# A change to a kernel

A Trainium2 kernel in raw Bass. Each change is traced through the code before it is run; then its result is given, and at the end why.

## The kernel

This version passes the check below. Parts that the changes do not touch are left out, as marked.

~~~python
from contextlib import ExitStack
from math import factorial
import concourse.bass as bass
from concourse import mybir
ALU = mybir.AluOpType
ACT = mybir.ActivationFunctionType
F32 = mybir.dt.float32
F16 = mybir.dt.float16
BF16 = mybir.dt.bfloat16
AX = mybir.AxisListType.X
ds = bass.ds
P = 128
LN_EPS = 1e-5
FFN_EPS = 1e-12
M_MIN = 1.00000095367431640625
HS = 16.0
WS = 64.0
MASKED = -1e30
def sandwich(nc, x, w_all, b_all, wout, bout, thr, log_k, qk_scale, wr, w1, b1, wo, bo, gamma, beta, out):
    N, C = x.shape
    H = log_k.shape[1]
    D = C // H
    NE, _, FI = w1.shape
    NP_ = w_all.shape[1]
    NT = N // P
    TB = 2
    NB = NT // TB
    FC = FI // P
    QI, KI, VI, II, AI = 0, C, 2 * C, 3 * C, 3 * C + 1
    G4 = 4
    NG = NT // G4
    CH = 1024
# ... lines 33 to 38 left out
    YW = H // 2 * (D + 1)
# ... lines 40 to 48 left out
    with ctx:
# ... lines 50 to 53 left out
        def sem(name):
            return ctx.enter_context(nc.semaphore(name))
        xin = sb("xin", [P, NT, C])
        yatt = xin
        big = sb("big", [P, NT * NP_])
        proj = big[:, :].rearrange("p (t n) -> p t n", n=NP_)
        oma = proj[:, :, AI:AI + H]
        acf = sb("acf", [P, NT, H])
        spk = sb("spk", [P, NT])
        gfac = sb("gfac", [P, NT, 2, H])
        tmt = sb("tmt", [P, NT, 2, H])
# ... lines 65 to 75 left out
        rin = sb("rin", [P, TB * H])
# ... lines 77 to 80 left out
        sc1 = sb("sc1", [P, 4])
        st6 = sb("st6", [P, NT, 6])
        mu = sb("mu", [P, NT])
        var = sb("var", [P, NT])
        tmp = sb("tmp", [P, 2, NT])
        nmr = sb("nmr", [P, NT])
# ... lines 87 to 89 left out
        sq = zaf[:, 0:nvec * D].rearrange("p (v d) -> p v d", d=D)
        s7 = zbf[:, 0:nvec]
        nrm = zbf[:, nvec:2 * nvec]
        mk = zbf[:, 2 * nvec:3 * nvec]
        xn = zaf[:, nvec * D:nvec * D + 2 * G4 * C].rearrange("p (u t n) -> p u t n", u=2, t=G4)
        xnt = zbf[:, 3 * nvec:3 * nvec + 2 * G4 * C].rearrange("p (u n) -> p u n", u=2)
        acc = zbf[:, 5 * nvec:6 * nvec]
        sig = zaf[:, nvec * D + 2 * G4 * C:nvec * D + 2 * G4 * C + NT * (H + 1)].rearrange("p (t n) -> p t n", n=H + 1)
        o = nvec * D + 2 * G4 * C + NT * (H + 1)
        wall = zaf[:, o:o + NP_]
        ball = zaf[:, o + NP_:o + 2 * NP_]
# ... lines 101 to 106 stand in the diff
        o += FC * C
        wouts = big[:, o:o + C]
        o += C
        wrs = big[:, o:o + NE]
# ... lines 111 to 123 left out
        w1h = big[:, o:o + NE * FI // 2].bitcast(F16).rearrange("p (e f) -> p e f", e=NE)
        o += NE * FI // 2
        b16 = big[0:LO + NE, o:o + FI // 2].bitcast(F16)
        o += FI // 2
        ht16 = big[:, o:o + 2 * GT].bitcast(F16).rearrange("p (u s n) -> p u s n", u=2, s=2)
# ... lines 129 to 136 stand in the diff
        br = zaf[:, NT * C:2 * NT * C].rearrange("p (t n) -> p t n", n=C)
        hln = zaf[:, 2 * NT * C:3 * NT * C].rearrange("p (t n) -> p t n", n=C)
        ycp = zbf[:, 0:2 * GC].rearrange("p (u n) -> p u n", u=2)
        ytr = zbf[:, 2 * GC:4 * GC].rearrange("p (u n) -> p u n", u=2)
        hs = ycp
# ... lines 142 to 153 left out
        rank = zbf[:, 4 * GC + 256:4 * GC + 256 + NE]
        score = [ps(f"score{n}", [P, CH]) for n in range(2)]
        tra = [ps(f"tra{n}", [P, 512]) for n in range(2)]
        bld = ps("bld", [P, 8 * P], F16)
# ... lines 158 to 164 stand in the diff
        stat_ok = sem("stat_ok")
        root_ok = sem("root_ok")
        rstd_ok = sem("rstd_ok")
        xn_ok = sem("xn_ok")
        xnt_ps = sem("xnt_ps")
        xnt_ok = sem("xnt_ok")
        proj_ps = sem("proj_ps")
        proj_ok = sem("proj_ok")
        dve_a = sem("dve_a")
        act_a = sem("act_a")
        act_p = sem("act_p")
        fac_ok = sem("fac_ok")
# ... lines 177 to 200 left out
        xc_in = sem("xc_in")
        c_tr = sem("c_tr")
        c_ev = sem("c_ev")
        c_pj = sem("c_pj")
        ao_ok = sem("ao_ok")
# ... lines 206 to 208 left out
        h_tr = sem("h_tr")
# ... lines 210 to 224 left out
        hs_ok = sem("hs_ok")
        hln_ok = sem("hln_ok")
        tm_ps = sem("tm_ps")
        stat_c = sem("stat_c")
        root_c = sem("root_c")
        rstd_c = sem("rstd_c")
        nrm_ok = sem("nrm_ok")
        bn_ok = sem("bn_ok")
        dve_b = sem("dve_b")
        x1_ok = sem("x1_ok")
# ... lines 235 to 238 left out
        h16_ok = sem("h16_ok")
        oh_zero = sem("oh_zero")
        ln_step = sem("ln_step")
        stat_g = sem("stat_g")
# ... lines 243 to 248 stand in the diff
        EUC, HYP = 0, 1
# ... lines 250 to 261 stand in the diff
            sp.dma_start(wrs, wr).then_inc(wc_in, 16)
            sp.dma_start(w1s, w1.rearrange("e p f -> p e f")).then_inc(wc_in, 16)
            sp.dma_start(wos, wo.rearrange("(k p) n -> p k n", p=P)).then_inc(wc_in, 16)
            sp.dma_start(b1s[0:NE, :], b1).then_inc(wc_in, 16)
            sp.dma_start(b1s[LO:LO + NE, :], b1).then_inc(wc_in, 16)
            sp.dma_start(bos, bo.broadcast_to([P, C])).then_inc(wc_in, 16)
            sp.dma_start(gams, gamma.broadcast_to([P, C])).then_inc(wc_in, 16)
            sp.dma_start(bets, beta.broadcast_to([P, C])).then_inc(wc_in, 16)
            sp.wait_ge(t_ps, NB * HALVES)
            sp.dma_start(x1, xv).then_inc(xc_in, 16)
            ov = out.rearrange("(t p) n -> p t n", p=P)
            with sp.Fori(0, NG) as n:
                sp.wait_ge(fin_ok, n + 1)
                sp.dma_start(ov[:, ds(n * G4, G4), :], x1[:, ds(n * G4, G4), :]).then_inc(out_ok, 16)
            sp.wait_ge(out_ok, 16 * NG)
        def reuse(eng, signal, count):
            if not (isinstance(count, int) and count <= 0):
                eng.wait_ge(signal, count)
        def groups(eng, group):
            group(0, 0)
            group(1, 1)
            with eng.Fori(1, NG // 2) as i:
                group(i * 2, 0)
                group(i * 2 + 1, 1)
        def expert_groups(eng, group):
            group(0, 0)
            group(1, 1)
            with eng.Fori(1, NG // 2 - 1) as i:
                group(i * 2, 0)
                group(i * 2 + 1, 1)
            group(NG - 2, 0)
            group(NG - 1, 1, last=True)
# ... lines 294 to 308 left out
        def _(pool):
# ... lines 310 to 323 left out
            def tokens(b):
# ... lines 325 to 346 left out
                for t in range(TB):
                    for side in range(2):
                        src = vec[:, t, 2 * side:2 * side + 2, :, :].rearrange("p a h d -> p (a h) d")
                        src = src.unsqueeze(2).broadcast_to([P, 2 * H, 2, D])
                        dst = stk[:, t, 2 * side:2 * side + 2, :, :, :].rearrange("p a h s d -> p (a h) s d")
# ... lines 352 to 360 left out
                high, low, src = views[-1]
# ... lines 362 to 364 left out
            def factors(b, par, first):
                if not first:
                    pool.wait_ge(x_ok, (b - 1) * NC_)
                nc.gpsimd.tensor_copy(acb[:, par, :].rearrange("p (t h) -> p t h", h=H),
                                      acf[:, ds(b * TB, TB), :]).then_inc(v_ok, 1)
# ... lines 370 to 377 left out
            def subtract(b, par, c):
                tt = CHUNKS[c][0]
                pool.wait_ge(sc_ok, b * NC_ + c + 1)
                pool.sem_inc(seen)
                for h, col, width in heads_of(c):
                    v = za[:, par, c, col:col + width]
                    last = nc.gpsimd.tensor_scalar(v, v, -1.0, mxs[:, par, tt * H + h:tt * H + h + 1],
                                                   ALU.mult, ALU.add)
                last.then_inc(sub_ok, 1)
            def add_roots(s, par, c):
# ... lines 388 to 393 stand in the diff
                    tokens(s + 1)
                for c in range(NC_):
                    if has_prev:
                        subtract(s - 1, 1 - par, c)
# ... lines 398 to 404 left out
            def scaled_halves(w, high, low, k0):
                nc.gpsimd.tensor_scalar(w, w, WS, 0.0, ALU.mult, ALU.add).then_inc(w16_step, 1)
                pool.wait_ge(w16_step, k0 + 1)
                nc.gpsimd.tensor_scalar(high, w, 1.0, 0.0, ALU.mult, ALU.add).then_inc(w16_step, 1)
# ... lines 409 to 415 left out
            nc.gpsimd.tensor_scalar(b16[0:NE, :], b1s[0:NE, :], WS, 0.0, ALU.mult, ALU.add).then_inc(w16_ok, 1)
            scaled_halves(b1s[LO:LO + NE, :], b_low, b_low, 3).then_inc(w16_ok, 1)
            pool.wait_ge(w16_ok, 3)
            def group2(n, u):
                pool.wait_ge(hs_ok, n + 1)
                nc.gpsimd.tensor_copy(hln[:, ds(n * G4, G4), :],
                                      hs[:, u, :].rearrange("p (t n) -> p t n", n=C)).then_inc(hln_ok, 1)
            groups(pool, group2)
        @block.tensor
# ... lines 425 to 443 stand in the diff
                for g in range(4):
                    for t in range(TB):
                        src = stk[:, t, 2 * side + kind, 4 * g:4 * g + 4, :, :].rearrange("p h s d -> p (h s d)")
                        last = nc.tensor.transpose(bld[:, (g * TB + t) * P:(g * TB + t + 1) * P], src, ident16[:, :])
# ... lines 448 to 494 left out
            def attend(b, par, c):
# ... lines 496 to 499 left out
                for j in range(2):
# ... lines 501 to 503 left out
                    for g in quads:
                        h = 4 * g + rows[j]
                        half, place = divmod(h, H // 2)
# ... lines 507 to 594 left out
            pe.wait_ge(proj_ok, NT)
# ... lines 596 to 601 left out
            attend(NB - 1, 1, 4)
            turn(NB - 1, 1, 5)
            attend(NB - 1, 1, 5)
            pe.wait_ge(y_ok, NB - 1)
# ... lines 606 to 624 stand in the diff
                    pe.wait_ge(hs_ok, n + 1)
                    reuse(pe, oht_ok, n)
                    for k in range(G4):
                        last = nc.tensor.transpose(bldf[:, k * P:(k + 1) * P], hs[:, u, k * P:(k + 1) * P],
                                                   ident[:, :])
                    last.then_inc(h_tr, 1)
                elif part == 1:
                    pe.wait_ge(h_ev, n + 1)
                    for k in range(G4):
                        last = nc.tensor.matmul(bldf[:, k * NE:(k + 1) * NE], hts[:, u, k * P:(k + 1) * P], wrs,
                                                start=True, stop=True)
                    last.then_inc(lg_ps, 1)
                else:
                    pe.wait_ge(oh_ok, n + 1)
                    pe.sem_inc(seen)
                    for k in range(G4):
                        last = nc.tensor.transpose(bldf[0:OW, k * P:(k + 1) * P], oh[:, u, k, :], ident[:, :])
                    last.then_inc(oh_tr, 1)
# ... lines 643 to 683 left out
            def expert_group(n, u, last=False):
                up(n, u, last)
                down(n)
                if not last:
                    biases(n + 1, 1 - u)
# ... lines 689 to 695 left out
        @block.scalar
        def _(act):
            act.wait_ge(dve_a, 1)
            nc.scalar.activation(curv[:, 1, :], curv[:, 0, :], ACT.Exp).then_inc(act_a, 1)
# ... lines 700 to 726 stand in the diff
                                     ACT.Copy).then_inc(opd_ok, 1)
            def log(s, par, c):
                if c < ZV:
                    act.wait_ge(z_ok, s * ZV + c + 1)
# ... lines 731 to 733 left out
            def exps(b, c):
                for j in range(2):
# ... lines 736 to 738 left out
                    nc.scalar.activation(pt[:, k % 4, :], tra[j][:, :], ACT.Exp, scale=-1.0).then_inc(exp_ok, 1)
# ... lines 740 to 743 left out
            def step(s, par, has_prev=True, has_two=True, work=True, build=True):
                if work:
                    for c in range(NC_):
# ... lines 747 to 749 left out
                        nc.scalar.activation(za[:, par, c, :], zb[:, c, :], ACT.Sqrt,
                                             scale=0.5 / (HS * HS)).then_inc(s1_ok, 1)
                        act.wait_ge(s1_ok, s * NC_ + c + 1)
                        nc.scalar.activation(zb[:, c, :], zb[:, c, :], ACT.Sqrt, bias=1.0,
                                             scale=0.5 / (HS * HS)).then_inc(s_ok, 1)
# ... lines 755 to 764 left out
                for c in range(NC_):
# ... lines 766 to 770 left out
                        evac(1 - par, HYP, 1, 4 * s + 5)
                    if has_prev and c < 5:
                        exps(s - 1, c)
                    if has_two and c == 0:
# ... lines 775 to 808 stand in the diff
                nc.scalar.activation(oht[:, u, :], bldf[0:OW, :], ACT.Copy).then_inc(oht_ok, 1)
            def gelu(n):
                reuse(act, dn_ps, n)
                for f in range(FC):
                    act.wait_ge(pre_ps, n * FC + f + 1)
                    nc.scalar.activation(gel[:, f, :], [score[0][:, 0:512], score[0][:, 512:1024], score[1][:, 0:512],
                                                        score[1][:, 512:1024]][f], ACT.Gelu,
                                         scale=1.0 / WS).then_inc(gel_ok, 1)
            def polish(n):
                for half in range(2):
                    act.wait_ge(stat_g, n * 2 + half + 1)
                    nc.scalar.activation(gnmr, gvar, ACT.Sqrt).then_inc(root_g, 1)
                    act.wait_ge(rstd_g, n * 2 + half + 1)
                    act.sem_inc(seen)
                    for k in range(G4):
                        v = br[:, ds(n * G4 + k, 1), :].rearrange("p a n -> p (a n)")
                        last = nc.scalar.activation(v, v, ACT.Identity, scale=gvar[:, k:k + 1], bias=gnmr[:, k:k + 1])
# ... lines 826 to 841 stand in the diff
            with act.Fori(1, NG // 2 - 1) as i:
                expert_group(i * 2, 0)
                expert_group(i * 2 + 1, 1)
            expert_group(NG - 2, 0, feeds=False)
# ... lines 846 to 848 left out
        def _(dve):
            V = nc.vector
            count_a = [0]
            def link(ins):
                count_a[0] += 1
                ins.then_inc(dve_a, 1)
                dve.wait_ge(dve_a, count_a[0])
            count_c = [0]
            def link_c(ins):
# ... lines 858 to 860 left out
            def moments(eps, chain, stats=(st6, mu, var, tmp[:, 0, :], tmp[:, 1, :])):
                st, m, v, t0, t1 = stats
                chain(V.tensor_tensor(m[:, :], st[:, :, 1], st[:, :, 4], ALU.add))
                chain(V.tensor_tensor(t0, st[:, :, 1], st[:, :, 4], ALU.subtract))
                chain(V.tensor_tensor(t1, st[:, :, 2], st[:, :, 5], ALU.add))
                chain(V.tensor_scalar(m[:, :], m[:, :], 0.5, None, ALU.mult))
                chain(V.scalar_tensor_tensor(t0, t0, 0.25, t0, ALU.mult, ALU.mult))
                chain(V.scalar_tensor_tensor(t0, t1, 1.0 / C, t0, ALU.mult, ALU.add))
                return V.tensor_scalar(v[:, :], t0, eps, None, ALU.add)
            def inverses(chain, stats=(mu, var, nmr)):
                m, v, r = stats
                chain(V.reciprocal(v[:, :], r[:, :]))
                return V.scalar_tensor_tensor(r[:, :], m[:, :], -1.0, v[:, :], ALU.mult, ALU.mult)
# ... lines 874 to 877 left out
            link(V.tensor_scalar(curv[:, 3, :], curv[:, 3, :], 1e-30, None, ALU.add))
            link(V.reciprocal(curv[:, 3, :], curv[:, 3, :]))
            link(V.scalar_tensor_tensor(curv[:, 2, :], curv[:, 2, :], 1e-30, curv[:, 3, :], ALU.add, ALU.mult))
            link(V.tensor_tensor(curv[:, 2, :], curv[:, 2, :], curv[:, 1, :], ALU.mult))
# ... lines 882 to 893 stand in the diff
                dve.wait_ge(dve_b, count_b[0])
            count_b = [0]
            link_b(V.tensor_scalar(curv[:, 2, :], curv[:, 2, :], 1e-6, None, ALU.add))
            link_b(V.reciprocal(curv[:, 2, :], curv[:, 2, :]))
            link_b(V.tensor_scalar(curv[:, 2, :], curv[:, 2, :], -4.0, None, ALU.mult))
# ... lines 899 to 950 stand in the diff
                    if c < ZV:
                        dve.wait_ge(z_ok, (s - 1) * ZV + c + 1)
                    else:
                        dve.wait_ge(zp_ok, (s - 1) * ZP + c - ZV + 1)
                V.tensor_scalar(zb[:, c, :], bank2[:, :], M_MIN * HS * HS, -HS * HS, ALU.max,
                                ALU.add).then_inc(w_ok, 1)
            def normalise(b):
                dve.wait_ge(ytr_ps, b + 1)
                V.reciprocal(rin[:, :], yv[:, :, D]).then_inc(yn_step, 1)
                dve.wait_ge(yn_step, b * 2 + 1)
                rv = rin[:, :].rearrange("p (t h) -> p t h", h=H)
                V.tensor_tensor(rv, rv, spk[:, ds(b * TB, TB)].unsqueeze(2).broadcast_to([P, TB, H]),
                                ALU.mult).then_inc(yn_step, 1)
                dve.wait_ge(yn_step, b * 2 + 2)
                V.tensor_tensor(yatt[:, ds(b * TB, TB), :].rearrange("p t (h d) -> p (t h) d", d=D), yv[:, :, 0:D],
                                rin[:, :].unsqueeze(2).broadcast_to([P, TB * H, D]), ALU.mult).then_inc(y_ok, 1)
# ... lines 967 to 999 left out
                        add_roots(s, par, n)
            steps(dve, step)
            normalise(NB - 1)
# ... lines 1003 to 1015 stand in the diff
                                bouts.unsqueeze(1).broadcast_to([P, G4, C]), ALU.add).then_inc(ao_ok, 1)
                dve.wait_ge(ao_ok, n + 1)
                for k in range(G4):
# ... lines 1019 to 1050 stand in the diff
                    dve.wait_ge(h_tr, n + 1)
                    V.tensor_copy(hts[:, u, :], bldf[:, :]).then_inc(h_ev, 1)
                    dve.wait_ge(h_ev, n + 1)
                    V.tensor_copy(ht16[:, u, 0, :], hts[:, u, :]).then_inc(h16_ok, 1)
                    dve.wait_ge(h16_ok, n * 2 + 1)
                    V.tensor_tensor(ht16[:, u, 1, :], hts[:, u, :], ht16[:, u, 0, :], ALU.subtract).then_inc(h16_ok, 1)
                    return
                dve.wait_ge(lg_ps, n + 1)
                V.tensor_copy(lg, bldf[:, 0:G4 * NE].rearrange("p (t e) -> p t e", e=NE)).then_inc(oh_step, 1)
                dve.wait_ge(oh_step, n * OS + 1)
                V.tensor_reduce(lgm, lg, AX, ALU.max).then_inc(oh_step, 1)
                dve.wait_ge(oh_step, n * OS + 2)
                V.tensor_tensor(lg, lg, lgm.unsqueeze(2).broadcast_to([P, G4, NE]), ALU.is_equal).then_inc(oh_step, 1)
                dve.wait_ge(oh_step, n * OS + 3)
                V.tensor_tensor(eqr, lg, rank.unsqueeze(1).broadcast_to([P, G4, NE]), ALU.mult).then_inc(oh_step, 1)
                dve.wait_ge(oh_step, n * OS + 4)
                V.tensor_reduce(eqm, eqr, AX, ALU.max).then_inc(oh_step, 1)
                dve.wait_ge(oh_step, n * OS + 5)
                V.tensor_tensor(ohb[:, u, :, :], eqr, eqm.unsqueeze(2).broadcast_to([P, G4, NE]),
                                ALU.is_equal).then_inc(oh_step, 1)
                for first in (0, LO):
                    last = V.tensor_tensor(oh[:, u, :, first:first + NE], eqr,
                                           eqm.unsqueeze(2).broadcast_to([P, G4, NE]), ALU.is_equal)
                last.then_inc(oh_ok, 1)
            def select(n, u, experts):
                dve.wait_ge(h16_ok, (n + 1) * 2)
                for e in experts:
                    dve.wait_ge(mk_ps, n * NE + e + 1)
                    if e < 2:
                        reuse(dve, pre_ps, n * FC)
                    else:
                        dve.wait_ge(xe_used, n * (NE - 1) + e - 1)
                    V.tensor_tensor(xte[:, e % 2, :, :], ht16[:, u, :, :],
                                    tra[e % 2][:, :].unsqueeze(1).broadcast_to([P, 2, GT]),
                                    ALU.mult).then_inc(xe_ok, 1)
            def finish(n):
                dve.wait_ge(dn_ps, n + 1)
                g = br[:, ds(n * G4, G4), :]
                V.tensor_tensor(g, yps[:, :].rearrange("p (t n) -> p t n", n=C),
                                bos.unsqueeze(1).broadcast_to([P, G4, C]), ALU.add).then_inc(yf_ok, 1)
                dve.wait_ge(yf_ok, n + 1)
                dve.wait_ge(hln_ok, n + 1)
                V.tensor_tensor(g, g, hln[:, ds(n * G4, G4), :], ALU.add).then_inc(yr_ok, 1)
                dve.wait_ge(yr_ok, n + 1)
                stats(n)
            def stats(n):
                dve.sem_inc(seen)
                for k in range(G4):
# ... lines 1099 to 1157 stand in the diff
    import numpy as np
    import concourse.bacc as bacc
    from concourse import mybir as _mybir
    from concourse.bass_utils import run_bass_kernel_spmd
# ... lines 1162 to 1191 left out
~~~

## The check

Each version is built for the chip and then run in the instruction-level simulator with its race detector on. The run must end, and the outputs must be finite and agree with the reference within bounds. A version can fail by a data race, a semaphore race, a deadlock, NaN or inf, wrong values, a read of memory that it has not written, or a refusal by the build. The simulator fills memory that was never written with NaN and refuses most reads of bytes that still belong to an earlier tile. The race detector takes semaphore waits and drains, with what follows from them, as order. Queue order serves between TensorE's matmuls and transposes, except in the row-tile case below; on another engine it does not order a compute instruction's write after an earlier compute instruction's read, whatever the distance. It also counts as data races, when nothing orders them, two engines on one PSUM bank and 32-partition quadrant, reads included; two matmuls from different row tiles of one tiling mode into one bank and quadrant; and two Pool instructions in which different Q7 cores both read or both write the same 16 partitions, the cores being counted from each operand's start partition. A wait on an engine's compute instruction covers its earlier compute instructions. Most reads of SBUF or PSUM bytes last written under another tensor's name are refused, padding included.

## Change 1, to the kernel above

~~~diff
--- before.py
+++ after.py
@@ -101,6 +101,7 @@
         o += 2 * NP_
         lk = zaf[:, o:o + H]
         curv = zaf[:, o + H:o + 5 * H].rearrange("p (k h) -> p k h", h=H)
+        PARTS = [(slice(a, b), slice(a * 2 * H, b * 2 * H)) for a, b in ((0, G4), (G4, NT))]
         w1s = big[:, 0:NE * FI].rearrange("p (e f) -> p e f", e=NE)
         o = NE * FI
         wos = big[:, o:o + FC * C].rearrange("p (k n) -> p k n", k=FC)
@@ -129,8 +130,10 @@
         o += 2 * GT
         gst = big[:, o:o + G4 * 6].rearrange("p (t n) -> p t n", n=6)
         o += G4 * 6
-        gmu, gvar, gnmr, gt0, gt1 = (big[:, o + n * G4:o + (n + 1) * G4] for n in range(5))
-        o += 5 * G4
+        pst = big[:, o:o + G4 * 6].rearrange("p (t n) -> p t n", n=6)
+        o += G4 * 6
+        gmu, gvar, gnmr, gt0, gt1, pmu, pvar, pnmr, pt0, pt1 = (big[:, o + n * G4:o + (n + 1) * G4] for n in range(10))
+        o += 10 * G4
         assert o <= NT * NP_
         GC = G4 * C
         x1 = zaf[:, 0:NT * C].rearrange("p (t n) -> p t n", n=C)
@@ -158,7 +161,7 @@
         yps = ps("yps", [P, 512])
         bldf = bld[:, :].bitcast(F32)
         yv = bldf[:, 0:TB * H * (D + 1)].rearrange("p (v d) -> p v d", d=D + 1)
-        x_in = sem("x_in")
+        x_in = [sem("x_in0"), sem("x_in1")]
         wa_in = sem("wa_in")
         cn_in = sem("cn_in")
         const_ok = sem("const_ok")
@@ -243,6 +246,11 @@
         root_g = sem("root_g")
         rstd_g = sem("rstd_g")
         nrm_g = sem("nrm_g")
+        nrm_p = sem("nrm_p")
+        stat_p = sem("stat_p")
+        root_p = sem("root_p")
+        rstd_p = sem("rstd_p")
+        pre_step = sem("pre_step")
         block = ctx.enter_context(nc.Block())
         seen = sem("seen")
         CONSTS = 8
@@ -250,12 +258,14 @@
         @block.sync
         def _(sp):
             xv = x.rearrange("(t p) n -> p t n", p=P)
-            sp.dma_start(xin[:, :, :], xv).then_inc(x_in, 16)
-            sp.dma_start(wall[:, :], w_all).then_inc(wa_in, 16)
-            sp.dma_start(ball[:, :], b_all.broadcast_to([P, NP_])).then_inc(wa_in, 16)
             sp.dma_start(lk[:, :], log_k.broadcast_to([P, H])).then_inc(cn_in, 16)
             sp.dma_start(sc1[:, 0:1], thr.broadcast_to([P, 1])).then_inc(cn_in, 16)
             sp.dma_start(sc1[:, 1:2], qk_scale.broadcast_to([P, 1])).then_inc(cn_in, 16)
+            for half in range(2):
+                t = slice(half * NT // 2, (half + 1) * NT // 2)
+                sp.dma_start(xin[:, t, :], xv[:, t, :]).then_inc(x_in[half], 16)
+            sp.dma_start(wall[:, :], w_all).then_inc(wa_in, 16)
+            sp.dma_start(ball[:, :], b_all.broadcast_to([P, NP_])).then_inc(wa_in, 16)
             sp.wait_ge(v_ok, 2 * NB)
             sp.dma_start(wouts, wout).then_inc(wc_in, 16)
             sp.dma_start(bouts, bout.broadcast_to([P, C])).then_inc(wc_in, 16)
@@ -388,6 +398,8 @@
                 pool.wait_ge(s_ok, s * NC_ + c + 1)
                 nc.gpsimd.tensor_tensor(za[:, par, c, :], za[:, par, c, :], zb[:, c, :], ALU.add).then_inc(zp_ok, 1)
             def step(s, par, has_prev=True, has_two=True, work=True, build=True):
+                if has_prev and not has_two:
+                    pool.wait_ge(fac_ok, 2)
                 if work:
                     factors(s, par, not has_prev)
                 if build:
@@ -425,19 +437,25 @@
         def _(pe):
             pe.wait_ge(const_ok, CONSTS)
             pe.wait_ge(wa_in, 32)
-            def group3(n, u):
+            def turn_x(n, u):
                 pe.wait_ge(xn_ok, n + 1)
-                reuse(pe, xnt_ok, n)
+                reuse(pe, xnt_ok, n - 1)
                 for k in range(G4):
                     last = nc.tensor.transpose(tra[u][:, k * P:(k + 1) * P], xn[:, u, k, :], ident[:, :])
                 last.then_inc(xnt_ps, 1)
+            def project_x(n, u):
                 pe.wait_ge(xnt_ok, n + 1)
                 for k in range(G4):
-                    reuse(pe, proj_ok, n * G4)
+                    reuse(pe, proj_ok, (n - 1) * G4 + k + 1)
                     nc.tensor.matmul(score[k // 2][:, (k % 2) * 512:(k % 2) * 512 + NP_],
                                      xnt[:, u, k * P:(k + 1) * P], wall[:, :],
                                      start=True, stop=True).then_inc(proj_ps, 1)
-            groups(pe, group3)
+            def group_a(n, u, last=False):
+                if not last:
+                    turn_x(n + 1, 1 - u)
+                project_x(n, u)
+            turn_x(0, 0)
+            expert_groups(pe, group_a)
             def fill(b, kind, side, idx):
                 pe.wait_ge(tok_ok, b + 1)
                 pe.wait_ge(opd_ok, idx)
@@ -606,19 +624,23 @@
             untangle(NB - 1, 4 * NB)
             pe.wait_ge(sc_ok, NB * NC_)
             pe.wait_ge(wc_in, 16 * 10)
-            def group4(n, u):
+            def turn_y(n, u):
                 pe.wait_ge(c_cp, n + 1)
-                reuse(pe, c_ev, n)
+                reuse(pe, c_ev, n - 1)
                 for k in range(G4):
                     last = nc.tensor.transpose(tra[u][:, k * P:(k + 1) * P], ycp[:, u, k * P:(k + 1) * P], ident[:, :])
                 last.then_inc(c_tr, 1)
+            def group_c(n, u, last=False):
+                if not last:
+                    turn_y(n + 1, 1 - u)
                 pe.wait_ge(c_ev, n + 1)
-                reuse(pe, ao_ok, n)
+                reuse(pe, ao_ok, n - 1)
                 for k in range(G4):
-                    last = nc.tensor.matmul(score[u][:, k * P:(k + 1) * P], ytr[:, u, k * P:(k + 1) * P], wouts,
+                    done = nc.tensor.matmul(score[u][:, k * P:(k + 1) * P], ytr[:, u, k * P:(k + 1) * P], wouts,
                                             start=True, stop=True)
-                last.then_inc(c_pj, 1)
-            groups(pe, group4)
+                done.then_inc(c_pj, 1)
+            turn_y(0, 0)
+            expert_groups(pe, group_c)
             pre_bank = [score[0][:, 0:512], score[0][:, 512:1024], score[1][:, 0:512], score[1][:, 512:1024]]
             def route(n, u, part):
                 if part == 0:
@@ -700,27 +722,51 @@
             nc.scalar.activation(sc1[:, 2:3], sc1[:, 1:2], ACT.Exp, scale=-1.0).then_inc(act_a, 1)
             act.wait_ge(act_a, 1)
             nc.scalar.activation(curv[:, 2, :], curv[:, 1, :], ACT.Ln, bias=1.0).then_inc(act_a, 1)
-            act.wait_ge(stat_ok, 1)
-            nc.scalar.activation(nmr[:, :], var[:, :], ACT.Sqrt).then_inc(root_ok, 1)
-            def group5(n, u):
-                act.wait_ge(rstd_ok, 1)
-                reuse(act, xnt_ps, n)
+            def root_x(half):
+                act.wait_ge(stat_ok, half + 1)
+                t = slice(half * NT // 2, (half + 1) * NT // 2)
+                nc.scalar.activation(nmr[:, t], var[:, t], ACT.Sqrt).then_inc(root_ok, 1)
+            def norm_x(n, u, half):
+                act.wait_ge(rstd_ok, half + 1)
+                reuse(act, xnt_ps, n - 1)
                 for k in range(G4):
                     last = nc.scalar.activation(
                         xn[:, u, k, :], xin[:, ds(n * G4 + k, 1), :].rearrange("p a n -> p (a n)"), ACT.Identity,
                         scale=var[:, ds(n * G4 + k, 1)], bias=nmr[:, ds(n * G4 + k, 1)])
                 last.then_inc(xn_ok, 1)
-            groups(act, group5)
-            with act.Fori(0, NG) as n:
+            def squares(n):
                 act.wait_ge(proj_ok, (n + 1) * G4)
                 nc.scalar.activation(
                     sq[:, ds(n * (G4 * 2 * H), G4 * 2 * H), :].rearrange("p (t v) d -> p t (v d)", t=G4),
                     proj[:, ds(n * G4, G4), 0:2 * C], ACT.Square).then_inc(act_p, 1)
-            act.wait_ge(dve_a, 8)
-            nc.scalar.activation(nrm, nrm, ACT.Sqrt).then_inc(root_ok, 1)
-            act.wait_ge(tm_ps, 1)
-            nc.scalar.activation(acc, acc, ACT.Sqrt, bias=1.0).then_inc(root_ok, 1)
-            nc.scalar.activation(sig, proj[:, :, II:II + H + 1], ACT.Exp, scale=-1.0).then_inc(root_ok, 1)
+            def factors(part):
+                t, v = PARTS[part]
+                act.wait_ge(dve_a, 8 + part)
+                nc.scalar.activation(nrm[:, v], nrm[:, v], ACT.Sqrt).then_inc(root_ok, 1)
+                act.wait_ge(tm_ps, part + 1)
+                nc.scalar.activation(acc[:, v], acc[:, v], ACT.Sqrt, bias=1.0).then_inc(root_ok, 1)
+                nc.scalar.activation(sig[:, t, :], proj[:, t, II:II + H + 1], ACT.Exp, scale=-1.0).then_inc(root_ok, 1)
+            def group_a(n, u, first=False, feeds=True):
+                act.wait_ge(xnt_ps, n + 1)
+                reuse(act, proj_ps, (n - 1) * G4)
+                nc.scalar.activation(xnt[:, u, :], tra[u][:, :], ACT.Copy).then_inc(xnt_ok, 1)
+                if not first:
+                    squares(n - 1)
+                if feeds:
+                    norm_x(n + 2, u, 1)
+            root_x(0)
+            norm_x(0, 0, 0)
+            norm_x(1, 1, 0)
+            root_x(1)
+            group_a(0, 0, first=True)
+            group_a(1, 1)
+            factors(0)
+            with act.Fori(1, NG // 2 - 1) as i:
+                group_a(i * 2, 0)
+                group_a(i * 2 + 1, 1)
+            group_a(NG - 2, 0, feeds=False)
+            group_a(NG - 1, 1, feeds=False)
+            squares(NG - 1)
             def evac(par, kind, side, idx):
                 act.wait_ge(fill_ok, idx + 1)
                 nc.scalar.activation(opd[:, par, 2 * side + kind, :, :].rearrange("p g n -> p (g n)"), bld[:, :],
@@ -775,34 +821,34 @@
                         feature_y(s - 2)
             evac(0, HYP, 0, 0)
             evac(0, HYP, 1, 1)
+            factors(1)
             steps(act, step)
             exps(NB - 1, 5)
             feature_y(NB - 1)
-            def group6(n, u):
+            def group_c(n, u):
                 act.wait_ge(c_tr, n + 1)
-                reuse(act, c_pj, n)
+                reuse(act, c_pj, n - 1)
                 nc.scalar.activation(ytr[:, u, :], tra[u][:, :], ACT.Copy).then_inc(c_ev, 1)
-            groups(act, group6)
-            def scaled(dst, src, t):
-                return nc.scalar.activation(dst, src.rearrange("p a n -> p (a n)"), ACT.Identity,
-                                            scale=var[:, ds(t, 1)], bias=nmr[:, ds(t, 1)])
-            def root(stage):
-                act.wait_ge(stat_c, stage + 1)
-                nc.scalar.activation(nmr[:, :], var[:, :], ACT.Sqrt).then_inc(root_c, 1)
-                act.wait_ge(rstd_c, stage + 1)
-            def in_place(stage):
-                with act.Fori(0, NG) as n:
-                    for k in range(G4):
-                        t = n * G4 + k
-                        last = scaled(br[:, ds(t, 1), :].rearrange("p a n -> p (a n)"), br[:, ds(t, 1), :], t)
-                    last.then_inc(nrm_ok, 1)
-            root(0)
-            in_place(0)
-            root(1)
-            def feed(n, u):
+            groups(act, group_c)
+            act.wait_ge(stat_c, 1)
+            nc.scalar.activation(nmr[:, :], var[:, :], ACT.Sqrt).then_inc(root_c, 1)
+            def norm_a(n):
+                act.wait_ge(rstd_c, 1)
                 for k in range(G4):
                     t = n * G4 + k
-                    last = scaled(hs[:, u, k * P:(k + 1) * P], x1[:, ds(t, 1), :], t)
+                    v = br[:, ds(t, 1), :].rearrange("p a n -> p (a n)")
+                    last = nc.scalar.activation(v, v, ACT.Identity, scale=var[:, ds(t, 1)], bias=nmr[:, ds(t, 1)])
+                last.then_inc(nrm_p, 1)
+            def root_p_of(n):
+                act.wait_ge(stat_p, n + 1)
+                nc.scalar.activation(pnmr, pvar, ACT.Sqrt).then_inc(root_p, 1)
+            def feed(n, u):
+                act.wait_ge(rstd_p, n + 1)
+                act.sem_inc(seen)
+                for k in range(G4):
+                    last = nc.scalar.activation(
+                        hs[:, u, k * P:(k + 1) * P], x1[:, ds(n * G4 + k, 1), :].rearrange("p a n -> p (a n)"),
+                        ACT.Identity, scale=pvar[:, k:k + 1], bias=pnmr[:, k:k + 1])
                 last.then_inc(hs_ok, 1)
             def route(n, u):
                 act.wait_ge(oh_tr, n + 1)
@@ -826,16 +872,22 @@
                     last.then_inc(nrm_g, 1)
             def expert_group(n, u, last=False, feeds=True, first=False):
                 if feeds:
-                    act.wait_ge(h_tr, n + 1)
-                    act.wait_ge(hln_ok, n + 1)
-                    feed(n + 2, u)
+                    norm_a(n + 2)
                 if not first:
                     polish(n - 1)
                 if not last:
                     route(n + 1, 1 - u)
+                if feeds:
+                    root_p_of(n + 2)
                 gelu(n)
-            feed(0, 0)
-            feed(1, 1)
+                if feeds:
+                    act.wait_ge(h_tr, n + 1)
+                    act.wait_ge(hln_ok, n + 1)
+                    feed(n + 2, u)
+            for n in range(2):
+                norm_a(n)
+                root_p_of(n)
+                feed(n, n)
             route(0, 0)
             expert_group(0, 0, first=True)
             expert_group(1, 1)
@@ -882,12 +934,6 @@
             link(V.scalar_tensor_tensor(curv[:, 2, :], lk[:, :], 0.0, curv[:, 2, :], ALU.max, ALU.add))
             n_before = count_a[0]
             assert n_before == 7
-            dve.wait_ge(x_in, 16)
-            with dve.Fori(0, NG) as n:
-                for k in range(G4):
-                    last = V.bn_stats(st6[:, ds(n * G4 + k, 1), :], xin[:, ds(n * G4 + k, 1), :])
-                last.then_inc(bn_ok, 1)
-            dve.wait_ge(bn_ok, NG)
             def link_b(ins):
                 count_b[0] += 1
                 ins.then_inc(dve_b, 1)
@@ -899,52 +945,73 @@
             link_b(V.tensor_scalar(sc1[:, 2:3], sc1[:, 2:3], 1.0, None, ALU.add))
             link_b(V.reciprocal(sc1[:, 2:3], sc1[:, 2:3]))
             link_b(V.tensor_scalar(sc1[:, 2:3], sc1[:, 2:3], 1.5, None, ALU.mult))
-            moments(LN_EPS, link_b).then_inc(stat_ok, 1)
-            dve.wait_ge(root_ok, 1)
-            inverses(link_b).then_inc(rstd_ok, 1)
+            def stats_x(half):
+                dve.wait_ge(x_in[half], 16)
+                with dve.Fori(half * NG // 2, (half + 1) * NG // 2) as n:
+                    for k in range(G4):
+                        last = V.bn_stats(st6[:, ds(n * G4 + k, 1), :], xin[:, ds(n * G4 + k, 1), :])
+                    last.then_inc(bn_ok, 1)
+                dve.wait_ge(bn_ok, (half + 1) * NG // 2)
+                t = slice(half * NT // 2, (half + 1) * NT // 2)
+                moments(LN_EPS, link_b, (st6[:, t], mu[:, t], var[:, t], tmp[:, 0, t], tmp[:, 1, t])).then_inc(stat_ok, 1)
+            def inverses_x(half):
+                t = slice(half * NT // 2, (half + 1) * NT // 2)
+                dve.wait_ge(root_ok, half + 1)
+                inverses(link_b, (mu[:, t], var[:, t], nmr[:, t])).then_inc(rstd_ok, 1)
+            stats_x(0)
+            inverses_x(0)
+            stats_x(1)
+            inverses_x(1)
             dve.wait_ge(wa_in, 32)
-            def group7(n, u):
-                dve.wait_ge(xnt_ps, n + 1)
-                reuse(dve, proj_ps, n * G4)
-                V.tensor_copy(xnt[:, u, :], tra[u][:, :]).then_inc(xnt_ok, 1)
+            def bias_x(n, u):
                 for k in range(G4):
                     dve.wait_ge(proj_ps, n * G4 + k + 1)
                     V.tensor_tensor(proj[:, ds(n * G4 + k, 1), :].rearrange("p a n -> p (a n)"),
                                     score[k // 2][:, (k % 2) * 512:(k % 2) * 512 + NP_], ball[:, :],
                                     ALU.add).then_inc(proj_ok, 1)
-            groups(dve, group7)
+            def factors(part):
+                t, v = PARTS[part]
+                roots = 2 + 3 * part
+                s7p, nrmp, mkp, accp, sigp = s7[:, v], nrm[:, v], mk[:, v], acc[:, v], sig[:, t, :]
+                link_b(V.tensor_reduce(s7p, sq[:, v, 1:D], AX, ALU.add))
+                link_b(V.tensor_tensor(mkp, s7p, sq[:, v, 0], ALU.subtract))
+                V.tensor_tensor(nrmp, s7p, sq[:, v, 0], ALU.add).then_inc(dve_a, 1)
+                dve.wait_ge(root_ok, roots + 1)
+                link_b(V.tensor_scalar(nrmp, nrmp, 1e-12, None, ALU.max))
+                link_b(V.reciprocal(nrmp, nrmp))
+                link_b(V.tensor_scalar(nrmp, nrmp, sc1[:, 2:3], None, ALU.mult))
+                link_b(V.tensor_tensor(mkp, mkp, nrmp, ALU.mult))
+                link_b(V.tensor_tensor(mkp, mkp, nrmp, ALU.mult))
+                link_b(V.tensor_scalar(mkp, mkp, 1e-8, None, ALU.max))
+                link_b(V.tensor_scalar(accp, mkp, 1.0 / factorial(15), None, ALU.mult))
+                for k in range(6, 0, -1):
+                    link_b(V.scalar_tensor_tensor(accp, accp, 1.0 / factorial(2 * k + 1), mkp, ALU.add, ALU.mult))
+                link_b(V.scalar_tensor_tensor(nrmp, accp, 1.0, nrmp, ALU.add, ALU.mult))
+                link_b(V.tensor_tensor(accp, nrmp, nrmp, ALU.mult))
+                V.tensor_tensor(accp, accp, s7p, ALU.mult).then_inc(tm_ps, 1)
+                nv = nrmp.rearrange("p (t q h) -> p t q h", q=2, h=H)
+                for qk, sign in ((0, -HS), (1, HS)):
+                    link_b(V.tensor_scalar(gfac[:, t, qk, :], nv[:, :, qk, :], sign, None, ALU.mult))
+                dve.wait_ge(root_ok, roots + 3)
+                link_b(V.tensor_scalar(tmt[:, t, :, :].rearrange("p t q h -> p (t q h)"), accp, HS, None, ALU.mult))
+                link_b(V.tensor_scalar(sigp, sigp, 1.0, None, ALU.add))
+                link_b(V.reciprocal(sigp, sigp))
+                link_b(V.tensor_scalar(spk[:, t], sigp[:, :, 0], sc1[:, 0:1], None, ALU.is_gt))
+                link_b(V.tensor_scalar(oma[:, t, :], sigp[:, :, 1:], -float(D) ** -0.5, float(D) ** -0.5,
+                                       ALU.mult, ALU.add))
+                V.tensor_tensor(acf[:, t, :], sigp[:, :, 1:],
+                                curv[:, 2:3, :].broadcast_to([P, t.stop - t.start, H]), ALU.mult).then_inc(fac_ok, 1)
+                dve.wait_ge(fac_ok, part + 1)
+            bias_x(0, 0)
+            bias_x(1, 1)
+            dve.wait_ge(act_p, 1)
+            factors(0)
+            with dve.Fori(1, NG // 2) as i:
+                bias_x(i * 2, 0)
+                bias_x(i * 2 + 1, 1)
             dve.wait_ge(act_p, NG)
             dve.wait_ge(proj_ok, NT)
-            link_b(V.tensor_reduce(s7, sq[:, :, 1:D], AX, ALU.add))
-            link_b(V.tensor_tensor(mk, s7, sq[:, :, 0], ALU.subtract))
-            V.tensor_tensor(nrm, s7, sq[:, :, 0], ALU.add).then_inc(dve_a, 1)
-            dve.wait_ge(root_ok, 2)
-            link_b(V.tensor_scalar(nrm, nrm, 1e-12, None, ALU.max))
-            link_b(V.reciprocal(nrm, nrm))
-            link_b(V.tensor_scalar(nrm, nrm, sc1[:, 2:3], None, ALU.mult))
-            link_b(V.tensor_tensor(mk, mk, nrm, ALU.mult))
-            link_b(V.tensor_tensor(mk, mk, nrm, ALU.mult))
-            link_b(V.tensor_scalar(mk, mk, 1e-8, None, ALU.max))
-            link_b(V.tensor_scalar(acc, mk, 1.0 / factorial(15), None, ALU.mult))
-            for k in range(6, 0, -1):
-                link_b(V.scalar_tensor_tensor(acc, acc, 1.0 / factorial(2 * k + 1), mk, ALU.add, ALU.mult))
-            link_b(V.scalar_tensor_tensor(nrm, acc, 1.0, nrm, ALU.add, ALU.mult))
-            link_b(V.tensor_tensor(acc, nrm, nrm, ALU.mult))
-            link_b(V.tensor_tensor(acc, acc, s7, ALU.mult))
-            nv = nrm.rearrange("p (t q h) -> p t q h", q=2, h=H)
-            for qk, sign in ((0, -HS), (1, HS)):
-                link_b(V.tensor_scalar(gfac[:, :, qk, :], nv[:, :, qk, :], sign, None, ALU.mult))
-            V.tensor_copy(rin[:, 0:1], sc1[:, 2:3]).then_inc(tm_ps, 1)
-            dve.wait_ge(root_ok, 4)
-            link_b(V.tensor_scalar(tmt[:, :, :, :].rearrange("p t q h -> p (t q h)"), acc, HS, None, ALU.mult))
-            link_b(V.tensor_scalar(sig, sig, 1.0, None, ALU.add))
-            link_b(V.reciprocal(sig, sig))
-            link_b(V.tensor_scalar(spk[:, :], sig[:, :, 0], sc1[:, 0:1], None, ALU.is_gt))
-            link_b(V.tensor_scalar(oma[:, :, :], sig[:, :, 1:], -float(D) ** -0.5, float(D) ** -0.5,
-                                   ALU.mult, ALU.add))
-            V.tensor_tensor(acf[:, :, :], sig[:, :, 1:], curv[:, 2:3, :].broadcast_to([P, NT, H]),
-                            ALU.mult).then_inc(fac_ok, 1)
-            dve.wait_ge(fac_ok, 1)
+            factors(1)
             def floor(s, c, bank2, has_prev):
                 dve.wait_ge(m_ps, s * NC_ + c + 1)
                 if has_prev:
@@ -1003,13 +1070,10 @@
             V.memset(oh, 0.0).then_inc(oh_zero, 1)
             dve.wait_ge(oh_zero, 1)
             dve.wait_ge(wc_in, 16 * 10)
-            def group8(n, u, first=False):
-                if not first:
-                    reuse(dve, c_tr, n - 1)
+            def stage_y(n, u):
+                reuse(dve, c_tr, n - 1)
                 V.tensor_copy(ycp[:, u, :].rearrange("p (t n) -> p t n", n=C),
                               yatt[:, ds(n * G4, G4), :]).then_inc(c_cp, 1)
-                if not first:
-                    project(n - 1, 1 - u)
             def project(n, u):
                 dve.wait_ge(c_pj, n + 1)
                 V.tensor_tensor(br[:, ds(n * G4, G4), :], score[u][:, 0:512].rearrange("p (t n) -> p t n", n=C),
@@ -1019,32 +1083,55 @@
                     last = V.bn_stats(st6[:, ds(n * G4 + k, 1), :], br[:, ds(n * G4 + k, 1), :])
                 last.then_inc(bn_ok, 1)
             dve.wait_ge(y_ok, NB)
-            group8(0, 0, first=True)
-            group8(1, 1)
-            with dve.Fori(1, NG // 2) as i:
-                group8(i * 2, 0)
-                group8(i * 2 + 1, 1)
-            project(NG - 1, 1)
+            stage_y(0, 0)
+            stage_y(1, 1)
+            def group_c(n, u, feeds=True):
+                if feeds:
+                    stage_y(n + 2, u)
+                project(n, u)
+            group_c(0, 0)
+            group_c(1, 1)
+            with dve.Fori(1, NG // 2 - 1) as i:
+                group_c(i * 2, 0)
+                group_c(i * 2 + 1, 1)
+            group_c(NG - 2, 0, feeds=False)
+            group_c(NG - 1, 1, feeds=False)
             dve.wait_ge(bn_ok, 2 * NG)
-            moments(LN_EPS, link_c).then_inc(stat_c, 1)
-            dve.wait_ge(root_c, 1)
-            inverses(link_c).then_inc(rstd_c, 1)
-            dve.wait_ge(xc_in, 16)
-            with dve.Fori(0, NG) as n:
-                dve.wait_ge(nrm_ok, n + 1)
-                V.tensor_tensor(x1[:, ds(n * G4, G4), :], x1[:, ds(n * G4, G4), :], br[:, ds(n * G4, G4), :],
-                                ALU.add).then_inc(x1_ok, 1)
-                dve.wait_ge(x1_ok, n + 1)
-                for k in range(G4):
-                    last = V.bn_stats(st6[:, ds(n * G4 + k, 1), :], x1[:, ds(n * G4 + k, 1), :])
-                last.then_inc(bn_ok, 1)
-            dve.wait_ge(bn_ok, 3 * NG)
             moments(LN_EPS, link_c).then_inc(stat_c, 1)
             for e in range(NE):
                 last = V.memset(rank[:, e:e + 1], float(NE - e))
             link_c(last)
-            dve.wait_ge(root_c, 2)
+            dve.wait_ge(root_c, 1)
             inverses(link_c).then_inc(rstd_c, 1)
+            dve.wait_ge(xc_in, 16)
+            PS = 8
+            def counted(signal, base):
+                count = [base]
+                def chain(ins):
+                    count[0] = count[0] + 1
+                    ins.then_inc(signal, 1)
+                    dve.wait_ge(signal, count[0])
+                return chain
+            def prepare(n, part):
+                xg = x1[:, ds(n * G4, G4), :]
+                if part == 0:
+                    dve.wait_ge(nrm_p, n + 1)
+                    V.tensor_tensor(xg, xg, br[:, ds(n * G4, G4), :], ALU.add).then_inc(x1_ok, 1)
+                elif part == 1:
+                    chain = counted(pre_step, n * PS)
+                    reuse(dve, hs_ok, n)
+                    dve.wait_ge(x1_ok, n + 1)
+                    dve.sem_inc(seen)
+                    for k in range(G4):
+                        last = V.bn_stats(pst[:, k:k + 1, :], x1[:, ds(n * G4 + k, 1), :])
+                    chain(last)
+                    moments(LN_EPS, chain, (pst, pmu, pvar, pt0, pt1)).then_inc(stat_p, 1)
+                else:
+                    dve.wait_ge(root_p, n + 1)
+                    inverses(counted(pre_step, n * PS + 7), (pmu, pvar, pnmr)).then_inc(rstd_p, 1)
+            for n in range(2):
+                for part in range(3):
+                    prepare(n, part)
             OS = 6
             def route(n, u, part):
                 if part == 0:
@@ -1099,59 +1186,57 @@
                     last = V.bn_stats(gst[:, k:k + 1, :], br[:, ds(n * G4 + k, 1), :])
                 last.then_inc(bn_ok, 1)
             LS = 16
-            def linked(base):
-                count = [base]
-                def chain(ins):
-                    count[0] = count[0] + 1
-                    ins.then_inc(ln_step, 1)
-                    dve.wait_ge(ln_step, count[0])
-                return chain
             gstats = (gst, gmu, gvar, gt0, gt1)
             ginv = (gmu, gvar, gnmr)
             def polish(n, part):
                 g = br[:, ds(n * G4, G4), :]
                 base = n * LS
                 if part == 0:
-                    dve.wait_ge(bn_ok, 3 * NG + n * 2 + 1)
-                    moments(FFN_EPS, linked(base), gstats).then_inc(stat_g, 1)
+                    dve.wait_ge(bn_ok, 2 * NG + n * 2 + 1)
+                    moments(FFN_EPS, counted(ln_step, base), gstats).then_inc(stat_g, 1)
                 elif part == 1:
                     dve.wait_ge(root_g, n * 2 + 1)
-                    inverses(linked(base + 6), ginv).then_inc(rstd_g, 1)
+                    inverses(counted(ln_step, base + 6), ginv).then_inc(rstd_g, 1)
                 elif part == 2:
-                    chain = linked(base + 7)
+                    chain = counted(ln_step, base + 7)
                     dve.wait_ge(nrm_g, n * 2 + 1)
                     chain(V.tensor_tensor(g, g, gams.unsqueeze(1).broadcast_to([P, G4, C]), ALU.mult))
                     chain(V.tensor_tensor(g, g, bets.unsqueeze(1).broadcast_to([P, G4, C]), ALU.add))
                     stats(n)
-                    dve.wait_ge(bn_ok, 3 * NG + n * 2 + 2)
+                    dve.wait_ge(bn_ok, 2 * NG + n * 2 + 2)
                     moments(LN_EPS, chain, gstats).then_inc(stat_g, 1)
                 elif part == 3:
                     dve.wait_ge(root_g, n * 2 + 2)
-                    inverses(linked(base + 15), ginv).then_inc(rstd_g, 1)
+                    inverses(counted(ln_step, base + 15), ginv).then_inc(rstd_g, 1)
                 else:
                     dve.wait_ge(nrm_g, n * 2 + 2)
                     V.tensor_tensor(x1[:, ds(n * G4, G4), :], x1[:, ds(n * G4, G4), :], g, ALU.add).then_inc(fin_ok, 1)
-            def expert_group(n, u, last=False, first=False):
+            def expert_group(n, u, last=False, first=False, feeds=True):
                 for part, e in enumerate(range(2, 7)):
                     select(n, u, (e,))
                     if not first:
                         polish(n - 1, part)
+                    if feeds and part == 0:
+                        prepare(n + 2, 0)
                     if not last and part in (1, 3):
                         route(n + 1, 1 - u, part // 2)
+                    if feeds and part == 4:
+                        prepare(n + 2, 1)
                 select(n, u, (7,))
                 if not last:
-                    select(n + 1, 1 - u, (0, 1))
+                    select(n + 1, 1 - u, (0,))
+                if feeds:
+                    prepare(n + 2, 2)
+                if not last:
+                    select(n + 1, 1 - u, (1,))
                 finish(n)
-            route(0, 0, 0)
-            route(0, 0, 1)
-            select(0, 0, (0, 1))
             expert_group(0, 0, first=True)
             expert_group(1, 1)
             with dve.Fori(1, NG // 2 - 1) as i:
                 expert_group(i * 2, 0)
                 expert_group(i * 2 + 1, 1)
-            expert_group(NG - 2, 0)
-            expert_group(NG - 1, 1, last=True)
+            expert_group(NG - 2, 0, feeds=False)
+            expert_group(NG - 1, 1, last=True, feeds=False)
             for part in range(5):
                 polish(NG - 1, part)
 def kernel(**inputs):
~~~

### Trace

**Step 1. Hunks in order.**
- Setup: `PARTS` splits the tiles into 0..G4 and G4..NT. `pst`, `pmu`, `pvar`, `pnmr`, `pt0` and `pt1` are carved from `big`.
- Semaphores: `x_in` becomes two. `nrm_p`, `stat_p`, `root_p`, `rstd_p` and `pre_step` are new.
- SP: small constants load first, then x in halves, then `wall` and `ball`.
- Pool: one wait on `fac_ok` 2 in the step with `has_prev and not has_two`.
- PE: `turn_x`/`project_x` and `turn_y`/`group_c` run one group ahead, over `tra`, `score`, `xnt_ok`, `proj_ok`, `c_ev`, `ao_ok`.
- ACT: half-wise roots, `xnt` evacuation, `squares`, `factors(0/1)`. Later `norm_a`, `root_p_of` and the new `feed` replace the full pass `in_place(0)`, the full-width `root(1)` and the old `feed`.
- DVE: `stats_x`, `inverses_x`, `bias_x`, `factors`, `stage_y`, `group_c`, `prepare`, `counted`; `polish` thresholds drop to `2 * NG`; `expert_group` interleaves `prepare`. The lines `route(0, 0, 0)`, `route(0, 0, 1)` and `select(0, 0, (0, 1))` are deleted.

**Step 2. Input and statistics.** Does each half have its own landing proof? `dve.wait_ge(x_in[half], 16)` guards a semaphore that one DMA uses, so 16 means landed. `bn_ok` reaches NG/2 and then NG, matching `(half + 1) * NG // 2`. `root_ok` reaches 1 and 2 for the two halves, and `inverses_x` waits for exactly these. Slices of `mu`, `var`, `nmr` and `tmp` are disjoint. Nothing is left open there.

**Step 3. Projection pipeline.** Is a `tra` bank rewritten too early? For n=0 and n=1, `reuse(pe, xnt_ok, n - 1)` drops out; `turn_x(2)` needs `xnt_ok` 1, which is ACT's read of `tra[0]`; `turn_x(3)` needs 2. `project_x(1)` at k waits for `proj_ok` k+1, DVE's read of that very bank. ACT rewrites `xnt[u]` for n=2 after `proj_ps` 4, the end of `project_x(0)`. `norm_x(2, 0, 1)` waits for `xnt_ps` 1, which frees `xn[0]`, and for `rstd_ok` 2. The last `norm_x` index is NG-1, from n=NG-3. The bank and buffer counts agree.

**Step 4. Factors in two parts.** ACT increments `root_ok` to 3, 4, 5 in part 0 and 6, 7, 8 in part 1. DVE uses `roots = 2 + 3 * part`, waiting for 3 and 5, then 6 and 8. `dve_a` goes 7, 8, 9 against `8 + part`; `tm_ps` goes 1, 2. Can part 0 hang? DVE needs `act_p` 1; ACT's `squares(0)` sits in `group_a(1)` and needs `proj_ok` 4, which `bias_x(0, 0)` has given. So both engines advance. `acc` starts at 5·nvec and `xnt` ends at 3·nvec + 2·G4·C; the value of NT is not printed, so this layout closes only if 2·G4·C is at most 2·nvec. The weight areas in `big` suggest an NT large enough.

**Step 5. Pool's early start.** Step 0 builds `tokens(1)`, tiles 2 and 3, inside part 0. Step 1 builds tiles 4 and 5, and `pool.wait_ge(fac_ok, 2)` precedes it. The earlier Pool wait on `fac_ok` is in left-out lines.

**Step 6. Output projection.** For n=2, `turn_y` waits for `c_cp` 3 and `c_ev` 1; DVE issues `stage_y(2, 0)` before `project(0, 0)`, so `c_cp` 3 needs only `c_tr` 1. PE's `score[u]` reuse waits for `ao_ok` n-1, the read two groups back. `bn_ok` ends at 2·NG, as the next wait requires.

**Step 7. `prepare`.** Steps per group: one `bn_stats` chain and six in `moments` give 7; `inverses` adds the eighth, matching `PS = 8` and the base `n * PS + 7`. Would `pmu` be rewritten while a read is pending? Part 1 waits for `hs_ok` n, and ACT's feed follows `rstd_p` n, so the last `inverses` instruction is covered too. For n=0: `nrm_p` 1, `stat_p` 1, `root_p` 1, `rstd_p` 1, `hs_ok` 1, then the same for n=1. Both prologues finish.

**Step 8. What did the deleted prologue provide?** On DVE, `route(n, u, 0)` waits for `h_tr`, writes `hts`, increments `h_ev`, then fills `ht16` and increments `h16_ok` twice. `route(n, u, 1)` gives `oh_ok`. `select(0, 0, (0, 1))` makes the first two `xe_ok`. The new prologue after `rstd_c` calls only `prepare(n, part)` for n in 0, 1. Does any new line call `route(0, ...)`? The only surviving call is `route(n + 1, 1 - u, part // 2)` inside `expert_group`, whose smallest argument is 1. The hunk header agrees with a real removal: 59 lines, 20 removed, 18 added, 57 left.

**Step 9. DVE into `expert_group(0, 0, first=True)`.** Its first trip has part=0, e=2 and calls `select(0, 0, (2,))`. Its first line is `dve.wait_ge(h16_ok, (n + 1) * 2)`, so DVE waits for `h16_ok` ≥ 2. The only increments of `h16_ok` in printed lines are in DVE's own `route` part 0. None has been issued; the next, `route(1, 1, 0)`, lies at part 1 of the same group, behind this wait. The value stays 0. DVE stops.

**Step 10. Can another engine release it?** PE's route part 1 for group 0 waits for `h_ev` 1, also a DVE increment from the missing `route(0, 0, 0)`. ACT's `route(0, 0)` waits for `oh_tr` 1, which needs `oh_ok` 1 from DVE. SP waits for `fin_ok` 1, which comes from `polish(0, 4)` in DVE's next group. Pool copies groups 0 and 1 into `hln`, then waits for `hs_ok` 3, which ACT never reaches. All five streams are blocked.

**Step 11. The rest, briefly.** Thresholds `2 * NG + n * 2 + 1` and `+ 2` match `finish` then `polish` part 2. `counted(ln_step, base + 15)` ends at 16 = `LS`. The ACT order `norm_a(n+2)`, `polish`, `route`, `root_p_of`, `gelu`, `feed` matches DVE's parts 0, 4 and the later part 2. These would not matter once DVE is stuck.

**Step 12. Weighing.** No race or unwritten read was found in the printed lines before the expert phase. The wait on `h16_ok` is unsatisfiable on every schedule, since its sole producer stands behind it on the same queue. The forecast is a deadlock at the start of the expert groups.

Verdict before the run: it deadlocks (chance of passing: 2 in 100).

### Result

The version deadlocked.

~~~text
DeadlockException: Deadlock detected!
simulate(): machine quiescent with 33 timeline(s) still parked — deadlock:
  core 0 I-2777: parked on SemWait { wait: SyncWait { sync_type: semaphore, id: 150, ant_name: Some("h_ev"), wait_mode: sem_ge_imm, wait_value: Some(1), wait_reg: None }, receive_overhead_ns: 29 }
  core 0 I-4919: parked on SemWait { wait: SyncWait { sync_type: semaphore, id: 153, ant_name: Some("oh_tr"), wait_mode: sem_ge_imm, wait_value: Some(1), wait_reg: None }, receive_overhead_ns: 8 }
[cut]
~~~

## Trying a fix

Steps 8 to 10 found it: `route(0, 0, 0)` and its two companions were deleted. The message fits: PE waits for `h_ev` 1 and ACT for `oh_tr` 1. DVE's `h16_ok` 2 wait is not visible in the cut text. The repair supplies group 0's routing and first selections after `prepare`.

~~~diff
--- before.py
+++ after.py
@@ -1231,4 +1231,7 @@
                     select(n + 1, 1 - u, (1,))
                 finish(n)
+            route(0, 0, 0)
+            route(0, 0, 1)
+            select(0, 0, (0, 1))
             expert_group(0, 0, first=True)
             expert_group(1, 1)
~~~

Both `prepare` prologues lead to `hs_ok` 2, so PE can give `h_tr` 1. The restored calls then give `h_ev` 1, `h16_ok` 2, `oh_ok` 1 and `xe_ok` 2, and later groups keep their counts. No storage is added. The remaining risk is a race or count slip in the expert phase that the deadlock hid, since that phase never ran; the printed orders of `prepare`, `polish` and `feed` agree, so a pass is likely. Chance of passing: 92 in 100.

The patched version passed the check.

The pass confirms that the three restored calls release the expert phase, and that no second fault showed in it; the patched version was not run on a chip. The patch cures the fault: it supplies the missing increments, adds no wait beyond those of the code before the change, and gives up neither an overlap nor a part of the change. The code shows no other place to mend.

## Why change 1 failed

The rule comes from the code: a wait whose only increment lies behind it in its own stream never passes. Before the change, the three calls for group 0 stood ahead of the loop body, which routes only group n + 1, so the first `select` found its count already raised. A chip would hang too (not run there): the Trainium skill's "Debugging Trainium Hangs" names unsatisfiable semaphore waits as a cause.

The trace in hindsight. Step 8 decided it by asking what the deleted prologue produced. Step 9 followed DVE to its first unsatisfiable wait, and step 10 named both waits that the message prints. These three steps hold, and so do the counts of steps 7 and 11 for `pre_step` and `ln_step`.

Step 4 rested on a guess: the value of `nvec` is not printed, and "suggest an NT large enough" does not prove that `xnt` stays clear of `acc`. Step 5 leaned on a Pool wait in left-out lines. The patched version passed with both unchanged, which settles them for the check only.

To carry over. When a change rewrites the prologue of a pipeline whose loop body always prepares group n + 1, check that group 0's calls still stand before the loop on every engine. For each deleted call, list the semaphores it raised and find who else raises them to their first awaited value.
